# A change to a kernel

A Trainium2 kernel in raw Bass. Each change is traced through the code before it is run; then its result is given, and at the end why.

## The inputs

From the reference program:

~~~python
kernel_name = 'mk_metaformer_d1_conv_nhwc256_r2_c9ecb4'
~~~

The reference program's inputs, by name, type and shape:

~~~text
x: float32 [16, 32, 32, 128]
L0_conv_w1: float32 [1, 1, 128, 32]
L0_conv_b1: float32 [1, 1, 1, 32]
L0_conv_w2: float32 [3, 3, 128, 32]
L0_conv_b2: float32 [1, 1, 1, 32]
L0_conv_w3: float32 [1, 1, 128, 1]
L0_conv_b3: float32 [1, 1, 1, 1]
L0_ffn_W_gat: float32 [128, 16]
L0_ffn_att_src: float32 [4, 4]
L0_ffn_att_dst: float32 [4, 4]
L0_ffn_b_gat: float32 [16]
L0_ffn_ln_gamma: float32 [16]
L0_ffn_ln_beta: float32 [16]
L0_ffn_W1: float32 [4, 128, 256]
L0_ffn_b1: float32 [4, 256]
L0_ffn_W2: float32 [4, 256, 128]
L0_ffn_b2: float32 [4, 128]
L0_ffn_edge_index: int32 [2, 524288]
~~~

## The kernel

This version passes the check below. Parts that the changes do not touch are left out, as marked.

~~~python
from contextlib import ExitStack
import concourse.bass as bass
from concourse import mybir
F32, I32, BF16 = mybir.dt.float32, mybir.dt.int32, mybir.dt.bfloat16
ALU, ACT, AX = mybir.AluOpType, mybir.ActivationFunctionType, mybir.AxisListType
P = 128
N_IMG, IMG_H, IMG_W, C = 16, 32, 32, 128
M = N_IMG * IMG_H * IMG_W
E = 524288
HEADS, EXPERTS = 4, 4
HE = HEADS * EXPERTS
HID = 2 * C
GROUPS, IMGS = 4, 4
TILES = IMGS * IMG_H * IMG_W // P
CHUNK = 512
CHUNKS = TILES * P // CHUNK
TPC = CHUNK // P
PADH, PADW = IMG_H + 2, IMG_W + 2
QUAD = 32
TAPS = [(dy, dx) for dy in range(3) for dx in range(3)]
FFN_CHUNKS = M // CHUNK
ROW = E // P
SRC_BITS = 14
KEY_BIAS = 512
REAL_END, VALID_END = M, 2 * M
BLOCKS = ROW // P
LEVELS = 7
BANK_T = 4
# ... lines 29 to 38 stand in the diff
STEPS = P // (LANES * NODES)
TERMS = SLOTS + 1
TAIL_BUFS = 4
NEG = -1e30
ROUND_MAGIC = 12582912.0
def key_bits_as_float(j):
    import numpy as np
    return float(np.array((j + KEY_BIAS) << SRC_BITS, np.int32).view(np.float32))
def program(nc, x, w1, b1, w2, b2, w3, b3, w_gat, att_src, att_dst, b_gat, ln_gamma, ln_beta,
            ffn_w1, ffn_b1, ffn_w2, ffn_b2, edge_index, out):
    ctx = ExitStack()
    with ctx:
        def sb(name, shape, dt=F32):
            return ctx.enter_context(nc.sbuf_tensor(name, shape, dt))
        def ps(name, shape, dt=F32):
            return ctx.enter_context(nc.psum_tensor(name, shape, dt))
        def sem(name):
            return ctx.enter_context(nc.semaphore(name))
        def bc(ap, axis, shape):
            return ap.unsqueeze(axis).to_broadcast(shape)
        x1_dram = nc.dram_tensor("x1_dram", [M, C], F32).ap()
# ... lines 60 to 66 stand in the diff
        XG = sb("XG", [P, TILES * C])
        ARENA_A = sb("ARENA_A", [P, IMGS * PADH * PADW])
        ARENA_D = sb("ARENA_D", [P, IMGS * PADH * PADW])
        ARENA_Y = sb("ARENA_Y", [P, 4 * CHUNK])
# ... lines 71 to 73 left out
        Y = [ARENA_Y[:, i * CHUNK:(i + 1) * CHUNK].rearrange("p (t c) -> p t c", c=C) for i in range(2)]
        YT = [ARENA_Y[:, (2 + i) * CHUNK:(3 + i) * CHUNK] for i in range(2)]
        HH = ARENA_A[:, 0:8 * CHUNK].rearrange("p (m n) -> p m n", n=CHUNK)
        YE = ARENA_D[:, 0:TPC * CHUNK].rearrange("p (t n) -> p t n", n=CHUNK)
        zeros = XT[:, (GROUPS - 1) * TILES * P:(GROUPS - 1) * TILES * P + P * WIDTH]
        node_rows = XG[:, 0:P * WIDTH].rearrange("p (l f) -> p l f", f=WIDTH)
        def node4(arena, at):
            return arena[:, at:at + P * HEADS].rearrange("p (l g) -> p l g", g=HEADS)
        a_dst, run_max, denom = (node4(XG, P * WIDTH + i * P * HEADS) for i in range(3))
# ... lines 83 to 89 stand in the diff
            assert at[0] <= M
            return XT[:, at[0] - n:at[0]]
        slot_rows = [in_xt(NODES * TERMS * WIDTH).rearrange("p (c k w) -> p c k w", c=NODES, w=WIDTH)
# ... lines 93 to 105 stand in the diff
        sign_bits = sb("sign_bits", [P, 8], I32)
        cw1, cw1_blocks = sb("cw1", [P, QUAD]), sb("cw1_blocks", [QUAD, 4, QUAD])
        comp, comp_d = (KC[0:QUAD, i * 1024:i * 1024 + 4 * (P + 4)].rearrange("p (i n) -> p i n", i=4) for i in range(2))
        w3_row, rec_a, rec_b = (KC[:, 2048 + i * P:2048 + (i + 1) * P] for i in range(3))
# ... lines 110 to 120 left out
        key_counts, key_totals = sb("key_counts", [P, 2]), sb("key_totals", [P, 2])
        counts_f, counts_i = sb("counts_f", [1, 4]), sb("counts_i", [1, 4], I32)
        iota_i, iota_f = sb("iota_i", [P, 2 * P], I32), sb("iota_f", [P, 2 * P])
        piv_i, piv_f = sb("piv_i", [P, 3, PIVOTS], I32), sb("piv_f", [P, 2, PIVOTS])
        hot_hi, hot_lo = sb("hot_hi", [P, 2, 2 * P], BF16), sb("hot_lo", [P, 2, P], BF16)
        hist = sb("hist", [P, 2, P])
        cum = KC[:, 3584:3584 + 2 * P].rearrange("p (g l) -> p g l", l=P)
        hist_tot, hist_off = sb("hist_tot", [P, 2]), sb("hist_off", [P, 2])
        win_i, win_f, thresholds = sb("win_i", [P, 2 * P], I32), sb("win_f", [P, 2 * P]), sb("thresholds", [P, 2 * P])
        starts, degree, max_deg = sb("starts", [P, 2, P + 1]), sb("degree", [P, 2, P]), sb("max_deg", [P, 1])
        src_buf = [sb(f"src_buf{h}", [P, COLS], I32) for h in range(2)]
        row_buf = [KC[:, h * COLS * WIDTH:(h + 1) * COLS * WIDTH].rearrange("p (t f) -> p t f", f=WIDTH) for h in range(2)]
# ... lines 133 to 140 stand in the diff
        gate = node4(KC, 2560)
        gate_t = KC[:, 3072:3584].rearrange("p (x l) -> p x l", x=EXPERTS)
        TA = [ps(f"TA{i}", [P, CHUNK]) for i in range(2)]
        MB = [ps(f"MB{i}", [P, CHUNK]) for i in range(2)]
        Z = ps("Z", [P, 2, CHUNK])
        PF = [ps(f"PF{i}", [P, CHUNK]) for i in range(2)]
        H = MB[0][:, 0:2 * P].rearrange("p (g l) -> p g l", l=P)
        PO = MB[1]
        names = """weights_in consts edges_in x_in comp_pe comp_dve
            var_ready std_ready norm_ready y_ready xres_ready yt_ready yt_out step1_ready a1_out
            conv_stage dz_out relu_out step3_ready x1_ready node_ready node_out_done node_stored x1_stored
# ... lines 152 to 160 stand in the diff
            [sem(f"{n}{h}") for h in range(2)] for n in ("src_copied", "rows_gathered", "rows_stored"))
        slot_idx_ready, slots_gathered, slots_used, e_ready, e_exp = (
# ... lines 163 to 169 stand in the diff
        x1_chunks = x1_dram.rearrange("(s t p) c -> s p t c", t=TPC, p=P)
        out_chunks = out.rearrange("b h w c -> (b h w) c").rearrange("(s t p) c -> s p t c", t=TPC, p=P)
        exp_chunks = expert_dram.rearrange("(s t p) c -> s p t c", t=TPC, p=P)
        node_groups = node_dram.rearrange("(g t p) c -> g p t c", t=TILES, p=P)
        adst_groups = adst_dram.rearrange("(g t p) c -> g p t c", t=TILES, p=P)
        payload_cols = payload[0:E].rearrange("(c t q) f -> c q t f", t=COLS, q=P)
        key_windows = keys_dram.rearrange("(r w) -> r w", w=STRIDE)
        keys_t = KB[:, :].rearrange("q (p j) -> q j p", j=BLOCKS)
        by_head = lambda ap: ap.rearrange("p l (g x) -> p l g x", g=HEADS)
        N_WEIGHTS = 24
# ... lines 180 to 186 stand in the diff
        @block.sync
        def _(sp):
            sp.dma_start(x_tiles, x_groups[0]).then_inc(S["x_in"], 16)
            edge_rows = edge_index.rearrange("a (p f) -> a p f", p=P)
            sp.dma_start(KA[:, :].bitcast(I32), edge_rows[0]).then_inc(S["edges_in"], 16)
            sp.dma_start(KB[:, :].bitcast(I32), edge_rows[1]).then_inc(S["edges_in"], 16)
# ... lines 193 to 212 left out
            for dst, src in loads:
                sp.dma_start(dst, src, allow_slow_non_contiguous=True).then_inc(S["weights_in"], 16)
            assert len(loads) == N_WEIGHTS - 1
            sp.wait_ge(S["consts"], 1)
            sp.dma_start(payload[0:E].rearrange("(a p b) f -> p a (b f)", p=P, b=P),
                         bc(zeros, 1, [P, E // (P * P), P * WIDTH])).then_inc(S["zeros_stored"], 16)
            sp.dma_start(payload[E:E + SLOTS], zeros[0:SLOTS, 0:WIDTH]).then_inc(S["zeros_stored"], 16)
            for g in range(GROUPS):
                sp.wait_ge(S["x1_ready"], CHUNKS * (g + 1))
                sp.dma_start(x1_groups[g], x_tiles).then_inc(S["x1_stored"], 16)
                sp.wait_ge(S["node_out_done"], CHUNKS * (g + 1))
                sp.dma_start(node_groups[g], node_out[:, :, 0:WIDTH]).then_inc(S["node_stored"], 16)
                sp.dma_start(adst_groups[g], node_out[:, :, WIDTH:]).then_inc(S["node_stored"], 16)
                sp.wait_ge(S["x1_stored"], 16 * (g + 1))
                sp.wait_ge(S["y_ready"], 2 * CHUNKS * (g + 1))
                if g + 1 < GROUPS:
                    sp.dma_start(x_tiles, x_groups[g + 1]).then_inc(S["x_in"], 16)
            sp.wait_ge(S["node_stored"], 32 * GROUPS)
            sp.dma_start(node_rows, node_dram.rearrange("(p l) f -> p l f", l=P)).then_inc(S["nodes_in"], 16)
# ... lines 232 to 262 stand in the diff
        @block.gpsimd
        def _(pool):
            pool.memset(zeros, 0.0).then_inc(S["consts"], 1)
            pool.memset(ident[:, :], 0.0).then_inc(S["consts"], 1)
# ... lines 267 to 275 left out
            pool.iota(win_i[:, :], [[M, 2], [1, P]], KEY_BIAS, P).then_inc(S["consts"], 1)
            pool.memset(ARENA_A[:, :], 0.0).then_inc(S["consts"], 1)
            pool.memset(ARENA_D[:, :], 0.0).then_inc(S["consts"], 1)
            for n, dist in enumerate((1, 2, 1)):
                pool.wait_ge(S["swap_ready"], n + 1)
                for q in range(4):
                    a, b = QUAD * q, QUAD * (q ^ dist)
# ... lines 283 to 314 stand in the diff
                with pool.Fori(0, STEPS) as i:
                    for h in range(LANES):
                        pool.wait_ge(slot_idx_ready[h], r * (STEPS + 1) + i + 1)
                        pool.wait_ge(slots_used[h], r * STEPS + i + 1)
                        settled(pool)
# ... lines 320 to 330 stand in the diff
            pe.wait_ge(S["consts"], 11)
            pe.wait_ge(S["weights_in"], 16 * (N_WEIGHTS - 1))
            pe.transpose(TA[0][0:QUAD, 0:P], cw1[:, :], ident[:, :]).then_inc(S["comp_pe"], 1)
            for i in range(3):
# ... lines 335 to 338 left out
            for i in range(4):
                last = pe.transpose(MB[0][:, QUAD * i:QUAD * (i + 1)], comp[:, i, 0:P], ident[0:QUAD, 0:QUAD])
            last.then_inc(S["comp_pe"], 1)
            pe.wait_ge(S["comp_dve"], 8)
            def norm_step1(g):
                for k in range(CHUNKS + 1):
# ... lines 345 to 347 left out
                    if k >= 1:
# ... lines 349 to 351 left out
                        elif g:
                            pe.wait_ge(S["node_out_done"], g * CHUNKS)
                        pe.matmul(MB[j % 2][:, :], E1[:, :], YT[(n - 1) % 2], start=True, stop=True
                                  ).then_inc(S["step1_ready"], 1)
            def norm_nodes(g):
                for k in range(CHUNKS + 1):
# ... lines 358 to 360 left out
                    if k >= 1:
# ... lines 362 to 366 left out
                        for t in range(TPC):
                            tok = (j * TPC + t) * P
                            last = pe.matmul(MB[j % 2][:, t * P:t * P + 2 * HEADS + HE], XT[:, tok:tok + P],
                                             node_w[:, :], start=True, stop=True)
                        last.then_inc(S["node_ready"], 1)
            def transpose_chunk(n):
# ... lines 373 to 375 left out
                for t in range(TPC):
                    last = pe.transpose(TA[n % 2][:, t * P:(t + 1) * P], Y[n % 2][:, t, :], ident[:, :])
                last.then_inc(S["yt_ready"], 1)
            def convolution(g):
                pe.wait_ge(S["a1_out"], CHUNKS * (g + 1))
                for i in range(4):
# ... lines 382 to 386 left out
                    for half in range(2):
                        for t, (dy, dx) in enumerate(TAPS):
                            y0 = half * (IMG_H // 2) + dy
                            for q in range(IMGS):
# ... lines 391 to 394 left out
                                else:
                                    k0 = QUAD * (i - 1)
                                    last = pe.matmul(Z[QUAD * q:QUAD * (q + 1), half, :], cw2[k0:k0 + QUAD, t, :],
# ... lines 398 to 400 left out
            def step3(g):
                pe.wait_ge(S["relu_out"], g * 16 + 16)
                for c in range(CHUNKS):
# ... lines 404 to 406 left out
                    for t in range(TPC):
# ... lines 408 to 410 left out
                        last = pe.matmul(MB[j % 2][:, t * P:(t + 1) * P], ones[0:1, :], b3_row[:, :],
# ... lines 412 to 423 left out
            def experts(n):
                for m in range(8):
                    pe.wait_ge(S["hid_out"], n * 8 + m + 1)
                    pe.matmul(PF[m % 2][:, :], W1[:, m // 2, (m % 2) * P:(m % 2) * P + P],
                              XT[:, bass.ds(n * CHUNK, CHUNK)], start=True, stop=True).then_inc(S["hid_ready"], 1)
                pe.wait_ge(S["hid_out"], n * 8 + 10)
                for t in range(TPC):
                    pe.wait_ge(S["exp_out"], n * TPC + t + 1)
                    pe.matmul(Z[:, t % 2, :], ones[0:1, :], b2r[:, :], start=True, stop=False, skip_group_check=True)
                    for x_ in range(EXPERTS):
                        for kk in range(2):
                            last = pe.matmul(Z[:, t % 2, x_ * C:(x_ + 1) * C], HH[:, 2 * x_ + kk, t * P:(t + 1) * P],
                                             W2[:, 2 * x_ + kk, :], start=False, stop=True, skip_group_check=True)
                    last.then_inc(S["exp_ready"], 1)
            pe.wait_ge(S["yt_out"], NORMS)
            pe.wait_ge(S["rows_sorted"], 1)
            for n in range(EVACS):
                if n >= 2:
                    pe.wait_ge(S["keys_evacuated"], n - 1)
                for q in range(BANK_T):
                    j = BANK_T * n + q
                    last = pe.transpose(TA[n % 2][:, q * P:(q + 1) * P], KA[:, j * P:(j + 1) * P], ident[:, :])
                last.then_inc(S["keys_transposed"], 1)
            for t in range(PIVOTS):
                pe.wait_ge(S["hot_ready"], t + 1)
                for g in range(2):
                    last = pe.matmul(H[:, g, :], hot_hi[:, t % 2, g * P:(g + 1) * P], hot_lo[:, t % 2, :],
                                     start=t == 0 and g == 0, stop=t == PIVOTS - 1, skip_group_check=True)
                last.then_inc(S["hist_done"], 1)
            pe.wait_ge(S["hist_tot_ready"], 1)
# ... lines 454 to 461 stand in the diff
            for x_ in range(EXPERTS):
                last = pe.transpose(TA[0][:, x_ * P:(x_ + 1) * P], gate[:, :, x_], ident[:, :])
            last.then_inc(S["gate_tr"], 1)
        @block.scalar
        def _(act):
            act.wait_ge(S["consts"], 11)
            def norm_chunk(n, k):
                if n >= 2:
                    act.wait_ge(S["yt_ready"], n - 1)
                for t in range(TPC):
                    tt = TPC * k + t
                    last = act.activation(Y[n % 2][:, t, :], x_tiles[:, tt, :], ACT.Identity,
                                          scale=rstd[:, tt:tt + 1], bias=shift[:, tt:tt + 1])
                last.then_inc(S["y_ready"], 1)
            def norm_step1(g):
                act.wait_ge(S["norm_ready"], 2 * g + 1)
                for k in range(CHUNKS + 2):
                    n = g * 2 * CHUNKS + k
                    if k < CHUNKS:
                        norm_chunk(n, k)
                        for t in range(TPC):
                            tt = TPC * k + t
                            last = act.activation(x_tiles[:, tt, :], x_tiles[:, tt, :], ACT.Identity,
                                                  scale=rstd1[:, tt:tt + 1], bias=shift[:, tt:tt + 1])
                        last.then_inc(S["xres_ready"], 1)
# ... lines 487 to 540 left out
            def experts(n):
# ... lines 542 to 546 left out
                for t in range(TPC):
                    act.wait_ge(S["exp_ready"], n * TPC + t + 1)
                    act.activation(YE[:, t, :], Z[:, t % 2, :], ACT.Copy).then_inc(S["exp_out"], 1)
                act.wait_ge(S["exp_out"], 2 + (n + 1) * TPC)
# ... lines 551 to 554 left out
                               TA[n % 2][:, :].rearrange("p (q c) -> p q c", c=P), ACT.Copy
                               ).then_inc(S["keys_evacuated"], 1)
            act.sem_inc(S["hid_out"], 2)
            act.sem_inc(S["exp_out"], 2)
# ... lines 559 to 573 stand in the diff
            act.activation(tmp_a, tmp_a, ACT.Exp).then_inc(S["logits_exp"], 1)
            for s in range(FFN_CHUNKS):
                act.wait_ge(S["tail_done"], s + 1)
                act.dma_start(out_chunks[s], tail_x[s % TAIL_BUFS]).then_inc(tail_out[s % TAIL_BUFS], 16)
            for h in range(TAIL_BUFS):
                act.wait_ge(tail_out[h], 16 * (FFN_CHUNKS // TAIL_BUFS))
        @block.vector
        def _(dve):
            chain = [0]
            def link(ins):
                chain[0] += 1
                ins.then_inc(S["dve_chain"], 1)
                dve.wait_ge(S["dve_chain"], chain[0])
            tt, ts, stt, cp, red = (dve.tensor_tensor, dve.tensor_scalar, dve.scalar_tensor_tensor,
                                    dve.tensor_copy, dve.tensor_reduce)
            dve.wait_ge(S["consts"], 11)
            def normalise(n, eps):
                for t in range(TILES):
                    last = dve.bn_aggr(mean_var[:, t, :], bn[:, t, :])
# ... lines 593 to 599 left out
            def token_stats(g):
                dve.wait_ge(S["x_in"], 16 * (g + 1))
                for t in range(TILES):
                    last = dve.bn_stats(bn[:, t, :], x_tiles[:, t, :])
# ... lines 604 to 637 left out
            def make_keys():
# ... lines 639 to 658 left out
                for i, end in enumerate((REAL_END, VALID_END)):
                    link(ts(B, A, key_bits_as_float(end), 0.0, ALU.is_lt, ALU.add, accum_out=key_counts[:, i:i + 1]))
                dve.memset(counts_f[:, :], 0.0).then_inc(S["counted"], 1)
            def gather_count():
                dve.wait_ge(S["totals_ready"], 1)
# ... lines 664 to 670 stand in the diff
            def exchange(src, dst, run, stride, n=ROW):
                if 2 * run <= n:
                    def part(b, d, h):
                        return b.rearrange("p (b d g h j) -> p b d g h j", d=2, g=run // (2 * stride), h=2,
# ... lines 675 to 680 left out
                for d in turns:
                    tt(part(dst, d, 0), part(src, d, 0), part(src, d, 1), ALU.max if d else ALU.min)
                    last = tt(part(dst, d, 1), part(src, d, 0), part(src, d, 1), ALU.min if d else ALU.max)
# ... lines 684 to 746 left out
            for g in range(GROUPS):
# ... lines 748 to 750 left out
                for i in range(3):
                    dve.wait_ge(S["conv_stage"], g * 4 + i + 1)
                    if i == 0:
                        dve.wait_ge(S["a1_out"], CHUNKS * (g + 1))
                    for q in range(IMGS):
                        r = slice(QUAD * i, QUAD * (i + 1))
                        stt(DZ[r, q, 1:1 + IMG_H, 1:1 + IMG_W],
                            Z[QUAD * q:QUAD * (q + 1), :, :].rearrange("p h (a b) -> p (h a) b", b=IMG_W),
                            cb2[QUAD * q:QUAD * (q + 1), :], A1[r, q, 1:1 + IMG_H, 1:1 + IMG_W],
                            ALU.add, ALU.subtract).then_inc(S["dz_out"], 1)
                    sort_steps(7)
                for c in range(CHUNKS):
# ... lines 763 to 768 left out
                    for t in range(TPC):
                        last = dve.bn_stats(bn[:, TPC * c + t, :], x_tiles[:, TPC * c + t, :])
                link(last)
                dve.wait_ge(S["y_ready"], 2 * CHUNKS * g + CHUNKS)
                normalise(2 * g + 1, 1e-5)
                if g == 0:
                    gather_count()
                sort_steps(8)
            sort_steps(ROW)
# ... lines 778 to 783 stand in the diff
            link(ts(piv_i[:, 1, :], piv_i[:, 0, :], float(-KEY_BIAS), None, ALU.add))
            link(ts(piv_i[:, 0, :], piv_i[:, 1, :], 7, None, ALU.logical_shift_right))
            link(ts(piv_i[:, 2, :], piv_i[:, 1, :], P - 1, None, ALU.bitwise_and))
            link(cp(piv_f[:, 0, :], piv_i[:, 0, :]))
            link(cp(piv_f[:, 1, :], piv_i[:, 2, :]))
            for t in range(PIVOTS):
                if t >= 2:
                    dve.wait_ge(S["hist_done"], t - 1)
                ts(hot_hi[:, t % 2, :], iota_f[:, :], piv_f[:, 0, t:t + 1], None, ALU.is_equal)
                ts(hot_lo[:, t % 2, :], iota_f[:, 0:P], piv_f[:, 1, t:t + 1], None, ALU.is_equal
                   ).then_inc(S["hot_ready"], 1)
            dve.wait_ge(S["hist_done"], PIVOTS)
            link(cp(hist[:, :, :], H))
            for g in range(2):
                link(dve.tensor_tensor_scan(cum[:, g, :], ones[:, :], hist[:, g, :], 0.0, ALU.mult, ALU.add))
            cp(hist_tot[:, :], cum[:, :, P - 1]).then_inc(S["hist_tot_ready"], 1)
            dve.wait_ge(S["offsets_ready"], 1)
            link(cp(hist_off[:, :], PO[:, 0:2]))
# ... lines 802 to 832 stand in the diff
            link(red(n, PO[0:1, 0:P], AX.X, ALU.max))
            link(ts(n, n, 1.0 / SLOTS, 0.5 - 0.5 / SLOTS, ALU.mult, ALU.add))
# ... lines 835 to 849 stand in the diff
                    done[0] += 1
# ... lines 851 to 859 stand in the diff
                              ALU.is_ge))
                assert done[0] == ROUND_OPS
                waits_done()
                with dve.Fori(0, STEPS) as i:
                    step = r * STEPS + i
                    ops = [0]
                    def slot_link(ins):
                        ops[0] += 1
                        ins.then_inc(S["slot_chain"], 1)
                        dve.wait_ge(S["slot_chain"], step * SLOT_OPS + ops[0])
# ... lines 870 to 877 stand in the diff
                        slot_link(stt(e, e, 0.2, e, ALU.mult, ALU.max))
                        ts(exps[h][:, :, SLOTS, :], run_max[:, cols(h), :], 0.0, None, ALU.add)
                        slot_link(stt(e, bc(unused[:, cols(h), :], 3, by_slot), NEG, e, ALU.mult, ALU.add))
                        waits_done()
                        slot_link(red(run_max[:, cols(h), :], exps[h].rearrange("p c k g -> p c g k"), AX.X, ALU.max))
                        tt(exps[h], exps[h], bc(run_max[:, cols(h), :], 2, [P, NODES, TERMS, HEADS]), ALU.subtract
# ... lines 884 to 894 stand in the diff
                                     bc(exps[h].rearrange("p c k g -> p (c k) g"), 3,
                                        [P, NODES * TERMS, HEADS, EXPERTS]), ALU.mult))
                        so_far = exps[h][:, :, SLOTS, :]
                        slot_link(tt(so_far, so_far, denom[:, cols(h), :], ALU.mult))
                        waits_done()
# ... lines 900 to 902 left out
                    for pair in range(0, LANES, 2):
                        weights(pair)
                        weights(pair + 1)
                        sums(pair)
                        dve.wait_ge(slots_used[pair], step + 2)
# ... lines 908 to 935 stand in the diff
            link(ts(node1[:, :], node1[:, :], 1.0 / HE, None, ALU.mult))
            link(tt(agg, agg, bc(node1[:, :], 2, [P, P, HE]), ALU.subtract))
            link(tt(tmp16, agg, agg, ALU.mult))
            link(red(node1[:, :], tmp16, AX.X, ALU.add))
            ts(node1[:, :], node1[:, :], 1.0 / HE, 1e-5, ALU.mult, ALU.add).then_inc(S["score_var"], 1)
# ... lines 941 to 956 left out
            tt(tmp_a, tmp_b, bc(node2[:, :], 2, [P, P, EXPERTS]), ALU.subtract).then_inc(S["logits_ready"], 1)
# ... lines 958 to 964 left out
            for s in range(FFN_CHUNKS):
                b = s % TAIL_BUFS
                dve.wait_ge(tail_in[b], 32 * (s // TAIL_BUFS + 1))
                for x_ in range(EXPERTS):
                    for t in range(TPC):
                        tile = TPC * s + t
                        last = stt(tail_x[b][:, t, :], tail_y[b][:, t, x_ * C:(x_ + 1) * C],
# ... lines 972 to 993 left out
~~~

## The check

Each version is built for the chip and then run in the instruction-level simulator with its race detector on. The run must end, and the outputs must be finite and agree with the reference within bounds. A version can fail by a data race, a semaphore race, a deadlock, NaN or inf, wrong values, a read of memory that it has not written, or a refusal by the build. The simulator fills memory that was never written with NaN and refuses most reads of bytes that still belong to an earlier tile. The race detector takes semaphore waits and drains, with what follows from them, as order. Queue order serves between TensorE's matmuls and transposes, except in the row-tile case below; on another engine it does not order a compute instruction's write after an earlier compute instruction's read, whatever the distance. It also counts as data races, when nothing orders them, two engines on one PSUM bank and 32-partition quadrant, reads included; two matmuls from different row tiles of one tiling mode into one bank and quadrant; and two Pool instructions in which different Q7 cores both read or both write the same 16 partitions, the cores being counted from each operand's start partition. A wait on an engine's compute instruction covers its earlier compute instructions. Most reads of SBUF or PSUM bytes last written under another tensor's name are refused, padding included.

## Change 1, to the kernel above

~~~diff
--- before.py
+++ after.py
@@ -29,10 +29,15 @@
 EVACS = BLOCKS // BANK_T
 STRIDE = 64
 PIVOTS = ROW // STRIDE
-WIN_COLS = 64
-WIN_BATCHES = P // WIN_COLS
+SHARE = 4
+SPAN = 2
+WINDOW = SPAN * STRIDE
+GROUPS_OF_NODES = 2 * P // SHARE
+WIN_COLS = 16
+WIN_BATCHES = GROUPS_OF_NODES // WIN_COLS
 WIDTH = HEADS + HE
 COLS = 16
+EARLY = 3
 SLOTS = 24
 NODES = 4
 LANES = 4
@@ -60,7 +65,7 @@
         expert_dram = nc.dram_tensor("expert_dram", [M, EXPERTS * C], F32).ap()
         node_dram = nc.dram_tensor("node_dram", [M, WIDTH], F32).ap()
         adst_dram = nc.dram_tensor("adst_dram", [M, HEADS], F32).ap()
-        keys_dram = nc.dram_tensor("keys_dram", [E], F32).ap()
+        keys_dram = nc.dram_tensor("keys_dram", [E + WINDOW], F32).ap()
         payload = nc.dram_tensor("payload", [E + SLOTS, WIDTH], F32).ap()
         KA, KB, KC = sb("KA", [P, ROW]), sb("KB", [P, ROW]), sb("KC", [P, ROW])
         XT = sb("XT", [P, M])
@@ -83,7 +88,6 @@
         agg = ARENA_D[:, TPC * CHUNK:TPC * CHUNK + P * HE].rearrange("p (l f) -> p l f", f=HE)
         tmp_a = node4(ARENA_D, TPC * CHUNK + P * HE)
         tmp_b = node4(ARENA_A, 8 * CHUNK)
-        e_last = node4(ARENA_Y, 0)
         at = [0]
         def in_xt(n):
             at[0] += n
@@ -93,13 +97,16 @@
                      for h in range(LANES)]
         e_buf = [in_xt(NODES * TERMS * HEADS) for h in range(LANES)]
         exps = [e.rearrange("p (c k g) -> p c k g", c=NODES, g=HEADS) for e in e_buf]
-        last_windows = [in_xt(NODES * STRIDE).rearrange("p (c w) -> p c w", w=STRIDE) for h in range(LANES)]
         msg = in_xt(NODES * TERMS * HE).rearrange("p (c k f) -> p c k f", c=NODES, f=HE)
         unused = in_xt(P * SLOTS).rearrange("p (l k) -> p l k", k=SLOTS)
         tmp16 = ARENA_A[:, 0:P * HE].rearrange("p (l f) -> p l f", f=HE)
         tail_y = [k[:, i * 2048:(i + 1) * 2048].rearrange("p (t n) -> p t n", n=CHUNK) for k in (KA, KB) for i in range(2)]
         tail_x = [KC[:, i * CHUNK:(i + 1) * CHUNK].rearrange("p (t c) -> p t c", c=C) for i in range(TAIL_BUFS)]
-        windows = [k[:, :].rearrange("p (c w) -> p c w", w=STRIDE) for k in (KA, KC)]
+        windows = [KA[:, i * 2048:(i + 1) * 2048].rearrange("p (c w) -> p c w", w=WINDOW) for i in range(2)]
+        below = KC[:, 1024:1024 + WIN_COLS * WINDOW].rearrange("p (c w) -> p c w", w=WINDOW)
+        win_at = KC[:, 3072:3072 + GROUPS_OF_NODES]
+        found = KC[:, 3200:3200 + WIN_COLS * SHARE].rearrange("p (c j) -> p c j", j=SHARE)
+        end_keys = KC[0:1, 3328:3328 + WINDOW]
         ident, ones = sb("ident", [P, P]), sb("ones", [P, P])
         before = sb("before", [P, P])
         signs, part_i = sb("signs", [P, 9]), sb("part_i", [P, 1], I32)
@@ -133,8 +140,8 @@
         last_row = sb("last_row", [P, WIDTH])
         slot_iota = sb("slot_iota", [P, SLOTS])
         slot_at, slot_end, slot_left = (ARENA_Y[:, 512 + i * P:512 + (i + 1) * P] for i in range(3))
-        slot_i = sb("slot_i", [P, 2, P + LANES * NODES], I32)
-        slot_idx = [sb(f"slot_idx{h}", [P, 2, NODES], I32) for h in range(LANES)]
+        slot_i = sb("slot_i", [P, P + LANES * NODES], I32)
+        slot_idx = [sb(f"slot_idx{h}", [P, NODES], I32) for h in range(LANES)]
         gat_par = sb("gat_par", [P, 3, HE])
         rank = KC[:, 2048:2560].rearrange("p (x l) -> p x l", x=EXPERTS)
         beat, node1, node2 = sb("beat", [P, P]), sb("node1", [P, P]), sb("node2", [P, P])
@@ -152,9 +159,10 @@
             zeros_stored hid_ready hid_out exp_ready exp_out exp_stored
             dve_chain counted counts_ready totals_ready
             swap_ready swapped rows_sorted keys_transposed keys_evacuated keys_stored sources_ready
-            hot_ready hist_done hist_tot_ready offsets_ready win_idx_ready starts_ready
-            boundary_in last_boundary_in last_starts_ready max_deg_ready max_deg_t rounds_ready
-            gpsimd_turns nodes_in merge_args merge_exps round_chain slot_chain vector_turns
+            hot_ready hist_done hist_tot_ready offsets_ready spread_ready spread_t window_rounds_ready win_idx_ready
+            windows_counted window_chain starts_ready end_keys_ready
+            boundary_ready max_deg_ready max_deg_t rounds_ready
+            gpsimd_turns nodes_in init_args init_exps round_chain slot_chain vector_turns
             score_var score_std logits_ready logits_exp gate_ready gate_tr tail_done""".split()
         S = {n: sem(n) for n in names}
         src_copied, rows_gathered, rows_stored = (
@@ -163,7 +171,7 @@
             [sem(f"{n}{h}") for h in range(LANES)]
             for n in ("slot_idx_ready", "slots_gathered", "slots_used", "e_ready", "e_exp"))
         tail_in, tail_out = ([sem(f"{n}{h}") for h in range(TAIL_BUFS)] for n in ("tail_in", "tail_out"))
-        win_in = [sem(f"win_in{i}") for i in range(WIN_BATCHES)]
+        win_in = [sem(f"win_in{i}") for i in range(2)]
         block = ctx.enter_context(nc.Block())
         x_groups = x.rearrange("b h w c -> (b h w) c").rearrange("(g t p) c -> g p t c", t=TILES, p=P)
         x1_groups = x1_dram.rearrange("(g t p) c -> g p t c", t=TILES, p=P)
@@ -180,7 +188,10 @@
         NORMS = GROUPS * 2 * CHUNKS
         def gather_trips(eng):
             eng.wait_ge(S["counts_ready"], 1)
-            return eng.value_load(counts_i[0:1, 0:1], min_val=1, max_val=ROW // (2 * COLS))
+            return eng.value_load(counts_i[0:1, 0:1], min_val=1, max_val=ROW // (2 * COLS) - EARLY)
+        def window_rounds(eng):
+            eng.wait_ge(S["window_rounds_ready"], 1)
+            return eng.value_load(counts_i[0:1, 2:3], min_val=1, max_val=E // WINDOW + 1)
         def slot_rounds(eng):
             eng.wait_ge(S["rounds_ready"], 1)
             return eng.value_load(counts_i[0:1, 1:2], min_val=1, max_val=-(-E // SLOTS))
@@ -232,31 +243,30 @@
             sp.dma_start(a_dst, adst_dram.rearrange("(p l) f -> p l f", l=P)).then_inc(S["nodes_in"], 16)
             sp.dma_start(last_row[:, :], node_dram[M - 1:M, :].to_broadcast([P, WIDTH])).then_inc(S["nodes_in"], 16)
             sp.wait_ge(S["rows_sorted"], 1)
-            sp.dma_start(keys_dram.rearrange("(p f) -> p f", p=P), KA[:, :]).then_inc(S["keys_stored"], 16)
-            trips = gather_trips(sp)
+            sp.dma_start(keys_dram[0:E].rearrange("(p f) -> p f", p=P), KA[:, :]).then_inc(S["keys_stored"], 16)
+            sp.wait_ge(S["end_keys_ready"], 1)
+            sp.dma_start(keys_dram[E:].unsqueeze(0), end_keys).then_inc(S["keys_stored"], 16)
             sp.wait_ge(S["zeros_stored"], 32)
             for h in range(2):
                 sp.sem_inc(rows_stored[h], 16)
+            def store_rows(trip):
+                for h in range(2):
+                    sp.wait_ge(rows_gathered[h], (trip + 1) * (16 * COLS))
+                    sp.dma_start(payload_cols[trip * 2 + h], row_buf[h][:, :, :]).then_inc(rows_stored[h], 16)
+            trips = gather_trips(sp)
+            with sp.Fori(0, EARLY) as i:
+                store_rows(i)
             with sp.Fori(0, trips) as i:
-                for h in range(2):
-                    sp.wait_ge(rows_gathered[h], (i + 1) * (16 * COLS))
-                    sp.dma_start(payload_cols[i * 2 + h], row_buf[h][:, :, :]).then_inc(rows_stored[h], 16)
-            sp.wait_ge(S["starts_ready"], 1)
-            sp.dma_start(starts[0:P - 1, 0, P:P + 1], starts[1:P, 0, 0:1],
-                         allow_slow_non_contiguous=True).then_inc(S["boundary_in"], 16)
-            sp.dma_start(starts[P - 1:P, 0, P:P + 1], key_totals[P - 1:P, 0:1]).then_inc(S["boundary_in"], 16)
+                store_rows(i + EARLY)
             def load_tail(s):
                 sp.dma_start(tail_y[s % TAIL_BUFS], exp_chunks[s]).then_inc(tail_in[s % TAIL_BUFS], 16)
                 sp.dma_start(tail_x[s % TAIL_BUFS], x1_chunks[s]).then_inc(tail_in[s % TAIL_BUFS], 16)
             for h in range(2):
-                sp.wait_ge(rows_stored[h], 16 + trips * 16)
+                sp.wait_ge(rows_stored[h], (1 + EARLY) * 16 + trips * 16)
+            sp.wait_ge(S["starts_ready"], 1)
             sp.wait_ge(S["exp_stored"], 16 + 16 * FFN_CHUNKS)
             for s in range(TAIL_BUFS):
                 load_tail(s)
-            sp.wait_ge(S["last_starts_ready"], 1)
-            sp.dma_start(starts[0:P - 1, 1, P:P + 1], starts[1:P, 1, 0:1],
-                         allow_slow_non_contiguous=True).then_inc(S["last_boundary_in"], 16)
-            sp.dma_start(starts[P - 1:P, 1, P:P + 1], key_totals[P - 1:P, 1:2]).then_inc(S["last_boundary_in"], 16)
             for s in range(TAIL_BUFS, FFN_CHUNKS):
                 sp.wait_ge(tail_out[s % TAIL_BUFS], 16 * (s // TAIL_BUFS))
                 load_tail(s)
@@ -283,32 +293,39 @@
                     pool.dma_start(KB[a:a + QUAD, :], KA[b:b + QUAD, :]).then_inc(S["swapped"], 16)
             def settled(eng):
                 eng.sem_inc(S["gpsimd_turns"], 1)
-            trips = gather_trips(pool)
-            pool.wait_ge(S["sources_ready"], 1)
-            pool.wait_ge(S["node_stored"], 32 * GROUPS)
-            with pool.Fori(0, trips) as i:
+            def gather_rows(trip):
                 for h in range(2):
-                    pool.wait_ge(rows_stored[h], 16 + i * 16)
+                    pool.wait_ge(rows_stored[h], 16 + trip * 16)
                     settled(pool)
-                    pool.tensor_copy(src_buf[h][:, :], KB[:, bass.ds(i * (2 * COLS) + h * COLS, COLS)].bitcast(I32)
+                    pool.tensor_copy(src_buf[h][:, :], KB[:, bass.ds(trip * (2 * COLS) + h * COLS, COLS)].bitcast(I32)
                                      ).then_inc(src_copied[h], 1)
-                    pool.wait_ge(src_copied[h], i + 1)
+                    pool.wait_ge(src_copied[h], trip + 1)
                     settled(pool)
                     for t in range(COLS):
                         pool.indirect_dma_start(
                             row_buf[h][:, t, :], None, node_dram,
                             bass.IndirectOffsetOnAxis(ap=src_buf[h][:, t:t + 1], axis=0)).then_inc(rows_gathered[h], 16)
-            pool.wait_ge(S["win_idx_ready"], 1)
-            pool.wait_ge(S["keys_stored"], 16)
+            pool.wait_ge(S["sources_ready"], 1)
+            pool.wait_ge(S["node_stored"], 32 * GROUPS)
+            with pool.Fori(0, EARLY) as i:
+                gather_rows(i)
+            pool.wait_ge(S["keys_stored"], 32)
+            with pool.Fori(0, window_rounds(pool)) as r:
+                pool.wait_ge(S["win_idx_ready"], r + 1)
+                for b in range(WIN_BATCHES):
+                    pool.wait_ge(S["windows_counted"], r * WIN_BATCHES + b + 1)
+                    settled(pool)
+                    for k in range(WIN_COLS):
+                        col = b * WIN_COLS + k
+                        pool.indirect_dma_start(
+                            windows[b % 2][:, k, :], None, key_windows,
+                            bass.IndirectOffsetOnAxis(ap=win_i[:, col:col + 1], axis=0)).then_inc(win_in[b % 2], 16)
+            trips = gather_trips(pool)
+            with pool.Fori(0, trips) as i:
+                gather_rows(i + EARLY)
             for h in range(2):
-                pool.wait_ge(rows_stored[h], 16 + trips * 16)
+                pool.wait_ge(rows_stored[h], (1 + EARLY) * 16 + trips * 16)
             settled(pool)
-            for b in range(WIN_BATCHES):
-                for k in range(WIN_COLS):
-                    col = b * WIN_COLS + k
-                    pool.indirect_dma_start(
-                        windows[b][:, k, :], None, key_windows,
-                        bass.IndirectOffsetOnAxis(ap=win_i[:, col:col + 1], axis=0)).then_inc(win_in[b], 16)
             pool.wait_ge(S["exp_ready"], TPC * FFN_CHUNKS)
             rounds = slot_rounds(pool)
             with pool.Fori(0, rounds) as r:
@@ -320,11 +337,7 @@
                         for t in range(NODES):
                             pool.indirect_dma_start(
                                 slot_rows[h][:, t, 0:SLOTS, :].rearrange("p k w -> p (k w)"), None, payload,
-                                bass.IndirectOffsetOnAxis(ap=slot_idx[h][:, 0, t:t + 1], axis=0)
-                            ).then_inc(slots_gathered[h], 16)
-                            pool.indirect_dma_start(
-                                last_windows[h][:, t, :], None, key_windows,
-                                bass.IndirectOffsetOnAxis(ap=slot_idx[h][:, 1, t:t + 1], axis=0)
+                                bass.IndirectOffsetOnAxis(ap=slot_idx[h][:, t:t + 1], axis=0)
                             ).then_inc(slots_gathered[h], 16)
         @block.tensor
         def _(pe):
@@ -454,8 +467,15 @@
             pe.matmul(PO[:, 0:2], before[:, :], hist_tot[:, :], start=True, stop=False, skip_group_check=True)
             pe.matmul(PO[:, 1:2], ones[:, :], hist_tot[:, 0:1], start=False, stop=True, skip_group_check=True
                       ).then_inc(S["offsets_ready"], 1)
+            pe.wait_ge(S["spread_ready"], 1)
+            pe.transpose(PO[0:1, 0:P], max_deg[:, 0:1], ident[:, :]).then_inc(S["spread_t"], 1)
             with pe.Fori(0, FFN_CHUNKS) as n:
                 experts(n)
+            pe.wait_ge(S["starts_ready"], 1)
+            for g in range(2):
+                last = pe.matmul(PO[0:P - 1, g:g + 1], ident[:, 1:P], starts[:, g, 0:1], start=g == 0, stop=g == 1,
+                                 skip_group_check=True)
+            last.then_inc(S["boundary_ready"], 1)
             pe.wait_ge(S["max_deg_ready"], 1)
             pe.transpose(PO[0:1, 0:P], max_deg[:, 0:1], ident[:, :]).then_inc(S["max_deg_t"], 1)
             pe.wait_ge(S["gate_ready"], 1)
@@ -559,15 +579,15 @@
             act.sem_inc(S["exp_stored"], 16)
             with act.Fori(0, FFN_CHUNKS) as n:
                 experts(n)
+            act.wait_ge(S["init_args"], 1)
+            act.activation(tmp_a, tmp_a, ACT.Exp)
+            act.activation(tmp_b, tmp_b, ACT.Exp).then_inc(S["init_exps"], 1)
             rounds = slot_rounds(act)
             with act.Fori(0, rounds) as r:
                 with act.Fori(0, STEPS) as i:
                     for h in range(LANES):
                         act.wait_ge(e_ready[h], r * STEPS + i + 1)
                         act.activation(e_buf[h], e_buf[h], ACT.Exp).then_inc(e_exp[h], 1)
-            act.wait_ge(S["merge_args"], 1)
-            act.activation(tmp_a, tmp_a, ACT.Exp)
-            act.activation(tmp_b, tmp_b, ACT.Exp).then_inc(S["merge_exps"], 1)
             act.wait_ge(S["score_var"], 1)
             act.activation(node1[:, :], node1[:, :], ACT.Sqrt).then_inc(S["score_std"], 1)
             act.wait_ge(S["logits_ready"], 1)
@@ -664,7 +684,7 @@
                 link(cp(key_totals[:, :], MB[0][:, 0:2]))
                 n = counts_f[0:1, 0:1]
                 per = 2 * COLS * P
-                link(ts(n, key_totals[0:1, 0:1], 1.0 / per, 0.5 - 0.5 / per, ALU.mult, ALU.add))
+                link(ts(n, key_totals[0:1, 0:1], 1.0 / per, 0.5 - 0.5 / per - EARLY, ALU.mult, ALU.add))
                 link(ts(n, n, ROUND_MAGIC, None, ALU.add))
                 link(ts(n, n, -ROUND_MAGIC, 1.0, ALU.add, ALU.max))
                 cp(counts_i[0:1, 0:1], n).then_inc(S["counts_ready"], 1)
@@ -778,6 +798,7 @@
             dve.wait_ge(S["keys_evacuated"], EVACS)
             ts(KB[:, :].bitcast(I32), KB[:, :].bitcast(I32), (1 << SRC_BITS) - 1, None, ALU.bitwise_and
                ).then_inc(S["sources_ready"], 1)
+            dve.memset(end_keys, key_bits_as_float(VALID_END)).then_inc(S["end_keys_ready"], 1)
             link(cp(iota_f[:, :], iota_i[:, :]))
             link(ts(thresholds[:, :].bitcast(I32), win_i[:, :], SRC_BITS, None, ALU.logical_shift_left))
             link(ts(piv_i[:, 0, :], KA[:, ::STRIDE].bitcast(I32), SRC_BITS, None, ALU.logical_shift_right))
@@ -802,31 +823,57 @@
             for g in range(2):
                 link(stt(cum[:, g, :], cum[:, g, :], hist_off[:, g:g + 1], hist[:, g, :], ALU.add, ALU.subtract))
             link(ts(win_f[:, :], cum[:, :, :].rearrange("p g l -> p (g l)"), -1.0, 0.0, ALU.add, ALU.max))
-            cp(win_i[:, :], win_f[:, :]).then_inc(S["win_idx_ready"], 1)
+            shared = lambda ap: ap.rearrange("p (c j) -> p c j", j=SHARE)
+            first_win = shared(win_f[:, :])[:, :, 0]
+            link(cp(win_at, first_win))
+            link(tt(win_i[:, 0:GROUPS_OF_NODES], shared(win_f[:, :])[:, :, SHARE - 1], first_win, ALU.subtract))
+            red(max_deg[:, :], win_i[:, 0:GROUPS_OF_NODES], AX.X, ALU.max).then_inc(S["spread_ready"], 1)
+            dve.wait_ge(S["spread_ready"], 1)
+            cp(win_i[:, 0:GROUPS_OF_NODES], win_at).then_inc(S["win_idx_ready"], 1)
+            dve.wait_ge(S["spread_t"], 1)
+            n = counts_f[0:1, 2:3]
+            link(red(n, PO[0:1, 0:P], AX.X, ALU.max))
+            link(ts(n, n, 1.0 / SPAN, 0.5 + 0.5 / SPAN, ALU.mult, ALU.add))
+            link(ts(n, n, ROUND_MAGIC, None, ALU.add))
+            link(ts(n, n, -ROUND_MAGIC, 1.0, ALU.add, ALU.max))
+            cp(counts_i[0:1, 2:3], n).then_inc(S["window_rounds_ready"], 1)
+            counted = hist[:, :, :].rearrange("p g l -> p (g l)")
+            link(dve.memset(counted, 0.0))
+            dve.sem_inc(S["windows_counted"], 2)
+            WINDOW_OPS = WIN_BATCHES * (2 * SHARE + 1) + 2
+            with dve.Fori(0, window_rounds(dve)) as r:
+                done = [0]
+                def window_link(ins):
+                    done[0] += 1
+                    ins.then_inc(S["window_chain"], 1)
+                    dve.wait_ge(S["window_chain"], r * WINDOW_OPS + done[0])
+                for b in range(WIN_BATCHES):
+                    dve.wait_ge(win_in[b % 2], r * (WIN_BATCHES // 2 * 16 * WIN_COLS) + (b // 2 + 1) * 16 * WIN_COLS)
+                    cols = slice(WIN_COLS * SHARE * b, WIN_COLS * SHARE * (b + 1))
+                    for j in range(SHARE):
+                        window_link(tt(below, windows[b % 2], bc(shared(thresholds[:, cols])[:, :, j], 2,
+                                                                 [P, WIN_COLS, WINDOW]), ALU.is_lt))
+                        window_link(red(found[:, :, j], below, AX.X, ALU.add))
+                    dve.sem_inc(S["windows_counted"], 1)
+                    window_link(tt(shared(counted[:, cols]), shared(counted[:, cols]), found, ALU.add))
+                window_link(ts(win_at, win_at, float(SPAN), float(E // STRIDE), ALU.add, ALU.min))
+                window_link(cp(win_i[:, 0:GROUPS_OF_NODES], win_at))
+                assert done[0] == WINDOW_OPS
+                dve.sem_inc(S["win_idx_ready"], 1)
+            for g in range(2):
+                cp(starts[:, g, P:P + 1], key_totals[:, g:g + 1])
+                last = stt(shared(starts[:, g, 0:P]),
+                           bc(shared(win_f[:, g * P:(g + 1) * P])[:, :, 0], 2, [P, P // SHARE, SHARE]), float(STRIDE),
+                           shared(hist[:, g, :]), ALU.mult, ALU.add)
+            last.then_inc(S["starts_ready"], 1)
             dve.wait_ge(S["nodes_in"], 48)
-            dve.wait_ge(S["yt_ready"], NORMS)
-            dve.wait_ge(S["step1_ready"], GROUPS * CHUNKS)
-            link(tt(run_max, node_rows[:, :, 0:HEADS], a_dst, ALU.add))
-            link(tt(e_last, bc(last_row[:, 0:HEADS], 1, [P, P, HEADS]), a_dst, ALU.add))
-            link(stt(run_max, run_max, 0.2, run_max, ALU.mult, ALU.max))
-            link(stt(e_last, e_last, 0.2, e_last, ALU.mult, ALU.max))
-            link(dve.memset(denom, 1.0))
-            link(cp(agg, node_rows[:, :, HEADS:]))
-            link(cp(slot_iota[:, :], iota_f[:, 0:SLOTS]))
-            link(dve.memset(slot_i[:, :, :], 0))
-            link(cp(slot_i[:, 1, 0:P], win_i[:, P:2 * P]))
-            for b in range(WIN_BATCHES):
-                dve.wait_ge(win_in[b], 16 * WIN_COLS)
-                w = windows[b]
-                cols = slice(WIN_COLS * b, WIN_COLS * (b + 1))
-                link(tt(w, w, bc(thresholds[:, cols], 2, [P, WIN_COLS, STRIDE]), ALU.is_lt))
-                link(red(hist[:, 0, cols], w, AX.X, ALU.add))
-            first_starts = lambda g: stt(starts[:, g, 0:P], win_f[:, g * P:(g + 1) * P], float(STRIDE), hist[:, g, :],
-                                         ALU.mult, ALU.add)
-            first_starts(0).then_inc(S["starts_ready"], 1)
-            dve.wait_ge(S["starts_ready"], 1)
-            dve.wait_ge(S["boundary_in"], 32)
-            link(tt(degree[:, 0, :], starts[:, 0, 1:P + 1], starts[:, 0, 0:P], ALU.subtract))
+            link(tt(tmp_a, node_rows[:, :, 0:HEADS], a_dst, ALU.add))
+            link(tt(tmp_b, bc(last_row[:, 0:HEADS], 1, [P, P, HEADS]), a_dst, ALU.add))
+            link(stt(tmp_a, tmp_a, 0.2, tmp_a, ALU.mult, ALU.max))
+            link(stt(tmp_b, tmp_b, 0.2, tmp_b, ALU.mult, ALU.max))
+            dve.wait_ge(S["boundary_ready"], 1)
+            link(cp(starts[0:P - 1, :, P], PO[0:P - 1, 0:2]))
+            link(tt(degree[:, :, :], starts[:, :, 1:P + 1], starts[:, :, 0:P], ALU.subtract))
             red(max_deg[:, :], degree[:, 0, :], AX.X, ALU.max).then_inc(S["max_deg_ready"], 1)
             dve.wait_ge(S["max_deg_t"], 1)
             n = counts_f[0:1, 1:2]
@@ -835,15 +882,31 @@
             link(ts(n, n, ROUND_MAGIC, None, ALU.add))
             link(ts(n, n, -ROUND_MAGIC, 1.0, ALU.add, ALU.max))
             cp(counts_i[0:1, 1:2], n).then_inc(S["rounds_ready"], 1)
+            link(ts(beat[:, :], degree[:, 1, :], 0.5, -2 * NEG, ALU.is_gt, ALU.mult))
+            link(ts(beat[:, :], beat[:, :], NEG, None, ALU.add))
+            link(tt(tmp_b, tmp_b, bc(beat[:, :], 2, [P, P, HEADS]), ALU.min))
+            link(tt(run_max, tmp_a, tmp_b, ALU.max))
+            link(tt(tmp_a, tmp_a, run_max, ALU.subtract))
+            tt(tmp_b, tmp_b, run_max, ALU.subtract).then_inc(S["init_args"], 1)
+            dve.wait_ge(S["init_exps"], 1)
+            per_head = [P, P, HEADS, EXPERTS]
+            link(tt(tmp_b, tmp_b, bc(degree[:, 1, :], 2, [P, P, HEADS]), ALU.mult))
+            link(tt(denom, tmp_a, tmp_b, ALU.add))
+            link(tt(by_head(agg), by_head(node_rows[:, :, HEADS:]), bc(tmp_a, 3, per_head), ALU.mult))
+            dve.wait_ge(S["exp_ready"], TPC * FFN_CHUNKS)
+            link(tt(by_head(tmp16), by_head(bc(last_row[:, HEADS:], 1, [P, P, HE])), bc(tmp_b, 3, per_head),
+                    ALU.mult))
+            link(tt(agg, agg, tmp16, ALU.add))
+            link(cp(slot_iota[:, :], iota_f[:, 0:SLOTS]))
+            link(dve.memset(slot_i[:, P:], 0))
             link(cp(slot_at[:, :], starts[:, 0, 0:P]))
             link(tt(slot_end[:, :], slot_at[:, :], degree[:, 0, :], ALU.add))
             rounds = slot_rounds(dve)
-            dve.wait_ge(S["exp_ready"], TPC * FFN_CHUNKS)
             for h in range(LANES):
                 dve.sem_inc(slots_used[h], 1)
             def waits_done():
                 dve.sem_inc(S["vector_turns"], 1)
-            ROUND_OPS, SLOT_OPS = 5, LANES * 9
+            ROUND_OPS, SLOT_OPS = 5, LANES * 7
             with dve.Fori(0, rounds) as r:
                 done = [0]
                 def round_link(ins):
@@ -851,9 +914,9 @@
                     ins.then_inc(S["round_chain"], 1)
                     dve.wait_ge(S["round_chain"], r * ROUND_OPS + done[0])
                 round_link(tt(node1[:, :], slot_end[:, :], slot_at[:, :], ALU.min))
-                round_link(cp(slot_i[:, 0, 0:P], node1[:, :]))
+                round_link(cp(slot_i[:, 0:P], node1[:, :]))
                 for h in range(LANES):
-                    cp(slot_idx[h][:, :, :], slot_i[:, :, h * NODES:(h + 1) * NODES]).then_inc(slot_idx_ready[h], 1)
+                    cp(slot_idx[h][:, :], slot_i[:, h * NODES:(h + 1) * NODES]).then_inc(slot_idx_ready[h], 1)
                 round_link(tt(slot_left[:, :], slot_end[:, :], slot_at[:, :], ALU.subtract))
                 round_link(ts(slot_at[:, :], slot_at[:, :], float(SLOTS), None, ALU.add))
                 round_link(tt(unused, bc(slot_iota[:, :], 1, [P, P, SLOTS]), bc(slot_left[:, :], 2, [P, P, SLOTS]),
@@ -870,8 +933,8 @@
                     by_slot = [P, NODES, SLOTS, HEADS]
                     cols = lambda h: bass.ds(i * (LANES * NODES) + h * NODES, NODES)
                     def weights(h):
-                        dve.wait_ge(slots_gathered[h], (step + 1) * (32 * NODES))
-                        ts(slot_idx[h][:, :, :], slot_i[:, :, bass.ds(i * (LANES * NODES) + (LANES + h) * NODES, NODES)],
+                        dve.wait_ge(slots_gathered[h], (step + 1) * (16 * NODES))
+                        ts(slot_idx[h][:, :], slot_i[:, bass.ds(i * (LANES * NODES) + (LANES + h) * NODES, NODES)],
                            0.0, None, ALU.add).then_inc(slot_idx_ready[h], 1)
                         e = exps[h][:, :, 0:SLOTS, :]
                         slot_link(tt(e, slot_rows[h][:, :, 0:SLOTS, 0:HEADS], bc(a_dst[:, cols(h), :], 2, by_slot), ALU.add))
@@ -884,11 +947,6 @@
                            ).then_inc(e_ready[h], 1)
                     def sums(h):
                         ts(slot_rows[h][:, :, SLOTS, HEADS:], agg[:, cols(h), :], 0.0, None, ALU.add)
-                        w = last_windows[h]
-                        slot_link(tt(w, w, bc(thresholds[:, bass.ds(i * (LANES * NODES) + h * NODES + P, NODES)], 2,
-                                              [P, NODES, STRIDE]), ALU.is_lt))
-                        waits_done()
-                        slot_link(red(hist[:, 1, cols(h)], w, AX.X, ALU.add))
                         dve.wait_ge(e_exp[h], step + 1)
                         split = lambda ap: ap.rearrange("p c k (g x) -> p (c k) g x", g=HEADS)
                         slot_link(tt(split(msg), split(slot_rows[h][:, :, :, HEADS:]),
@@ -908,28 +966,9 @@
                         sums(pair + 1)
                         dve.wait_ge(slots_used[pair + 1], step + 2)
                     assert ops[0] == SLOT_OPS
-            first_starts(1).then_inc(S["last_starts_ready"], 1)
-            dve.wait_ge(S["last_starts_ready"], 1)
-            dve.wait_ge(S["last_boundary_in"], 32)
-            link(tt(degree[:, 1, :], starts[:, 1, 1:P + 1], starts[:, 1, 0:P], ALU.subtract))
-            link(ts(beat[:, :], degree[:, 1, :], 0.5, -2 * NEG, ALU.is_gt, ALU.mult))
-            link(ts(beat[:, :], beat[:, :], NEG, None, ALU.add))
-            link(tt(e_last, e_last, bc(beat[:, :], 2, [P, P, HEADS]), ALU.min))
-            link(tt(tmp_b, run_max, e_last, ALU.max))
-            link(tt(tmp_a, run_max, tmp_b, ALU.subtract))
-            tt(tmp_b, e_last, tmp_b, ALU.subtract).then_inc(S["merge_args"], 1)
-            dve.wait_ge(S["merge_exps"], 1)
-            per_head = [P, P, HEADS, EXPERTS]
-            link(tt(tmp_b, tmp_b, bc(degree[:, 1, :], 2, [P, P, HEADS]), ALU.mult))
-            link(tt(denom, denom, tmp_a, ALU.mult))
-            link(tt(denom, denom, tmp_b, ALU.add))
             link(ts(denom, denom, 1e-16, None, ALU.add))
             link(dve.reciprocal(denom, denom))
-            link(tt(tmp_a, tmp_a, denom, ALU.mult))
-            link(tt(tmp_b, tmp_b, denom, ALU.mult))
-            tt(by_head(tmp16), by_head(bc(last_row[:, HEADS:], 1, [P, P, HE])), bc(tmp_b, 3, per_head), ALU.mult)
-            link(tt(by_head(agg), by_head(agg), bc(tmp_a, 3, per_head), ALU.mult))
-            link(tt(agg, agg, tmp16, ALU.add))
+            link(tt(by_head(agg), by_head(agg), bc(denom, 3, per_head), ALU.mult))
             par = lambda k: bc(gat_par[:, k, :], 1, [P, P, HE])
             link(tt(agg, agg, par(0), ALU.add))
             link(red(node1[:, :], agg, AX.X, ALU.add))
~~~

### Trace

1. The hunks, in order.
- Constants: SHARE 4, SPAN 2, WINDOW 128, 64 groups of nodes, WIN_COLS 16, WIN_BATCHES 4, EARLY 3.
- `keys_dram` grows by WINDOW; `e_last` and `last_windows` go; `windows` become two halves of KA; `below`, `win_at`, `found`, `end_keys` enter KC.
- `slot_i` and `slot_idx` lose a dimension; semaphores are renamed and added; `win_in` has two.
- SP: tail of keys stored, early trips, boundary DMAs removed.
- Pool: early gathers, window rounds, one gather per slot column.
- PE: a spread transpose and boundary matmuls in PO. ACT: the two exps move before the slot rounds.
- DVE: window search, starts, initial terms; `sums` loses its window count; SLOT_OPS becomes LANES * 7; the final merge shrinks.

2. KC space. ROW is 4096. `row_buf` takes 0:640, `below` 1024:3072, `win_at` 3072:3136, `found` 3200:3264, `end_keys` 3328:3456, `cum` 3584:3840. These are disjoint. `tail_x` covers 0:2048 and overlaps `below`; SP now has `sp.wait_ge(S["starts_ready"], 1)` before `load_tail`, which follows the last count. That closes it.

3. Who writes the key tail? `dve.memset(end_keys, ...)` raises `end_keys_ready`, SP stores 128 values to `keys_dram[E:]`, and Pool waits for `keys_stored` at 32. `win_at` is clamped to 8192, so the furthest gather reads E to E+128, exactly the end. The sentinel exceeds every threshold (largest 2M-1+512 before the shift), so it adds nothing.

4. Window rounds by hand. Spread 0 gives 0.75, rounded 1; spread 1 gives 1.25, 1; spread 2 gives 1.75, 2; spread 3 gives 2.25, 2. Needed is ceil((spread+1)/2): 1, 1, 2, 2. The counts agree.

5. Can Pool overwrite a window still being read? DVE starts `windows_counted` at 2. Batch 0 needs 1, batch 1 needs 2, batch 2 needs 3, which comes after batch 0 is counted. Round 1 batch 0 needs 5, after three counts. `win_in[0]` in round 0 reaches 256 for batch 0 and 512 for batch 2; DVE waits for 256, 512, then 768 in round 1. Each reuse is held back until the preceding wait passed, so no other increment can meet it. `win_i` is rewritten only after all four batches landed. WINDOW_OPS = 4*9+2 = 38, which matches the links.

6. KA before the windows. The store to `keys_dram` is behind `keys_stored`; PE's transposes are behind `keys_evacuated`; the pivot read is linked before `win_idx_ready`. Ordered.

7. Early trips. Pool and SP both run 3, then i + 3; waits are 16 + trip*16, final (1+3)*16 + trips*16. The count formula subtracts EARLY and is at least 1; at most 125 + 3 = 128 trips, the whole 4096 columns. No cycle appears: SP needs DVE's `end_keys_ready`, which needs nothing from Pool's gathers.

8. PO. The spread transpose follows DVE's linked `hist_off` copy. The boundary matmuls: the first has start and clears the bank, the second writes column 1, whose bit is clear, and overwrites, as the Trainium skill's PSUM page describes. `ident[:, 1:P]` gives row m the value of partition m+1. DVE reads after `boundary_ready`, and the next transpose waits for `max_deg_ready`, raised after the linked copy. Closed.

9. Initial terms. `tmp_a` and `tmp_b` are written after `nodes_in` 48, so all groups' convolution is over. ACT exponentiates both after `init_args`, and DVE waits for `init_exps`. `tmp16` overlays HH but is behind `exp_ready`. ACT reaches `init_args` after its experts; PE reaches the boundary matmuls after its own; neither awaits the slot rounds. The removed `yt_ready` and `step1_ready` waits are covered by `boundary_ready`, a later PE instruction, before `run_max` and `slot_at` are written. The algebra gives denom = exp(a) + degree*exp(b), matching agg.

10. Slot counts. Gathers per lane and step are 4*16 = 64, matching `(step + 1) * (16 * NODES)`. The last `slot_i` slice is 112 + 28 = 140 to 144, inside 144. Nine links less the two removed is seven.

11. The removed block in `sums` carried two links. What did they cover? The first line is `ts(slot_rows[h][:, :, SLOTS, HEADS:], agg[:, cols(h), :], 0.0, None, ALU.add)`, with no increment. Before the change, `slot_link(tt(w, w, ...))` came next on DVE: it incremented `slot_chain` and waited, which covered the earlier `ts`. Now the next lines are `dve.wait_ge(e_exp[h], step + 1)` and `slot_link(tt(split(msg), split(slot_rows[h][:, :, :, HEADS:]), ...))`.

12. Does the multiply read those bytes? `split` takes all 25 terms, index SLOTS = 24 included, columns 4:20: the very bytes that `ts` wrote, 4 nodes by 16 floats per partition.

13. Does `e_exp[h]` cover the `ts`? ACT raises it after `e_ready[h]`, which DVE raised at the end of `weights(h)`. In trip 0, lane 0: `weights(0)`, `weights(1)`, then `sums(0)` issues `ts`, and `e_exp0` >= 1 depends only on `weights(0)`. It may already be met. Lane 1: `sums(1)` issues `ts` and waits on `e_exp1`, again raised from `weights(1)`. Lanes 2 and 3, a middle trip and the last repeat this. The slot_link's own wait is after the reader. No DVE compute instruction stands between writer and reader.

14. Could same-engine order suffice? The Trainium skill's VectorE page says the drain between operations does not make a read after write safe and that a semaphore or an intervening operation is needed; consecutive operations were seen reading stale data. The check counts waits and drains as order. Hence a write and a read of one range with nothing ordering them, in every `sums`.

15. Other removed waits: `waits_done` only raises a semaphore. `agg` is rewritten later, after links. The final `denom` and `agg` steps are all linked.

16. Ranking. The window search, PO reuse and initial terms close. The unordered `ts` to `tt` pair on `slot_rows[h][:, :, SLOTS, HEADS:]` is present on every schedule, first in round 0, step 0, lane 0. The forecast is a data race there.

Verdict before the run: it fails with a data race (chance of passing: 10 in 100).

### Result

The version failed with a data race.

~~~text
RaceCondition: Single-core race (core 0)
READ(XT) without proper synchronization with prior op WRITE(XT) which is DVE instruction #1496, but this READ is only synchronized with DVE instructions through #1494.
Prior Instruction I-6890 : DVE TensorScalarPtr out=[dt.float32@XT_set+484:[[16384, 128], [500, 4], [1, 16]]] in=[dt.float32@ARENA_D_set:R[DVE_tmp_6897][[4624, 128], [1, 64]], 0] op0=AluOpType.add reverse0=False op1=AluOpType.bypass reverse1=False apply_transpose=False is_tensor_scalar_addr=False is_scalar_tensor_tensor=False is_tensor_tensor_scan=False negate_second_output=False 
Current Instruction I-6900 : DVE TensorTensor wait:S[e_exp0]>=R[DVE_tmp_6782] out=[dt.float32@XT_set+9600:[[16384, 128], [1, 1600]]] in=[dt.float32@XT_set+4:[[16384, 128], [20, 100], [1, 16]], dt.float32@XT_set+8000:[[16384, 128], [1, 400], [0, 4]]] op=AluOpType.mult  update:S[slot_chain]++1
~~~

## Trying a fix

Steps 11 to 14 found this fault. DVE instruction #1496, I-6890, is the `ts` writing XT from +484; I-6900 reads XT from +4, 100 rows of step 20, row 24 being +484, while ordered only through #1494. The `ts` needs its own `slot_link`, counted in `SLOT_OPS`.

~~~diff
--- before.py
+++ after.py
@@ -907,5 +907,5 @@
             def waits_done():
                 dve.sem_inc(S["vector_turns"], 1)
-            ROUND_OPS, SLOT_OPS = 5, LANES * 7
+            ROUND_OPS, SLOT_OPS = 5, LANES * 8
             with dve.Fori(0, rounds) as r:
                 done = [0]
@@ -947,5 +947,5 @@
                            ).then_inc(e_ready[h], 1)
                     def sums(h):
-                        ts(slot_rows[h][:, :, SLOTS, HEADS:], agg[:, cols(h), :], 0.0, None, ALU.add)
+                        slot_link(ts(slot_rows[h][:, :, SLOTS, HEADS:], agg[:, cols(h), :], 0.0, None, ALU.add))
                         dve.wait_ge(e_exp[h], step + 1)
                         split = lambda ap: ap.rearrange("p c k (g x) -> p (c k) g x", g=HEADS)
~~~

The `ts` now raises `slot_chain` and DVE waits for it before the multiply, in every lane. Eight links per lane make 32 per step, so the assertion and the register-based wait values agree. The link wait followed by the `e_exp` wait has the shape the passing kernel had. The window search and initial terms ran before this race; the remaining risk is the shortened final part after the slot rounds, or wrong values there, which seems small. Chance of passing: 87 in 100.

The patched version passed the check.

The run confirms that completing the `ts` before the product closes the race, and that 32 links per step satisfy the assertion and waits. It also bears the shortened final part out on these inputs; nothing was run on a chip. The patch cures the fault. It gives up one of the two `slot_link` waits per lane that the change had saved, so DVE waits for the copy before it reaches the `e_exp` wait.

## Why change 1 failed

What protected these lines before the change was `slot_link(tt(w, w, ...))`: its wait on `slot_chain` covered the unsignalled `ts` before it.

The deciding rule is from the check and the Trainium skill's VectorE page: the drain between operations does not make a read after write on VectorE safe, and the check takes as order only a covering wait or an explicit drain, with what follows from them. Here the reader meets the first node's term 24 some 384 elements in, and whether these bytes come back stale on a chip was not tested.

The trace in hindsight. Steps 11 to 14 hold and decide the case. Step 14's "consecutive operations were seen reading stale data" sums up the page; the measured cases are a `[P,1]` scalar operand and a copy of the writer's tail, not a long strided stream, so it does not show that this access goes stale on a chip. Recounted: 38 window operations, 128 trips, `slot_i` end 144. The seven links per lane rest partly on left-out lines, but the assertion passing at eight with the added link bears them out. The patched version keeps the window search and PO lines unchanged, which bears out steps 5 and 8 for the simulator.

To carry over. When a block is deleted between two instructions of one VectorE queue, list the waits that its links performed and check whether any earlier unsignalled write there is still covered before a later read or write of its bytes, and any earlier unsignalled read before a later write of them. A wait met through another engine covers, of this queue, only the instructions up to the one whose increment let that engine go on.
